# A change to a kernel

A Trainium2 kernel in raw Bass. Each change is traced through the code before it is run; then its result is given, and at the end why.

## The kernel

This version passes the check below. Parts that the changes do not touch are left out, as marked.

~~~python
from collections import namedtuple
from contextlib import ExitStack
import numpy as np
import concourse.bass as bass
from concourse import mybir
F32 = mybir.dt.float32
BF16 = mybir.dt.bfloat16
I32 = mybir.dt.int32
U32 = mybir.dt.uint32
ALU = mybir.AluOpType
ACT = mybir.ActivationFunctionType
AX = mybir.AxisListType
P = 128
B = 8
T = 256
D = 256
C = D // P
TT = T // P
N = B * T
H = 16
HU = 4
HT = P // 16
LW = P // H
CTX = 77
EPS = 1e-5
MASKED = -1e30
BANK = 512
W_COLS = 9984
DH16 = D // H
VA16 = DH16 + 1
XD = 64
XI = H * XD
# ... lines 33 to 42 left out
_WI = [2, 3, 1, 0, 2, 0]
_WJ = [3, 1, 2, 3, 0, 1]
def columns(parts):
    at, out = 0, {}
    for name, n in parts:
        out[name] = (at, n)
        at += n
# ... lines 50 to 59 stand in the diff
    columns(_XATT),
    columns([("w1", 8 * C * 256), ("w2", 8 * C * 256), ("gate_up", C * 512), ("down", C * 256), ("router", C * 9)]),
    columns(_MHA),
    columns(_XATT),
    columns([("keys", C * 1024), ("values", 8 * 256), ("sel", C * 16), ("route_scale", 1)]),
    columns(_MHA),
    columns(_MHA),
# ... lines 67 to 74 left out
def part(image, table, name, chunks=None):
    at, n = table[name]
    v = image[:, at:at + n]
    return v.rearrange("p (c n) -> p c n", c=chunks) if chunks else v
def tail_dve(nc, S, dve, meanwhile=None):
    for tt in range(TT):
        nc.vector.bn_stats(S.bst[:, tt, :], S.ysb[:, tt, :])
    dve.drain()
    for tt in range(TT):
        last = nc.vector.bn_aggr(S.mv[:, tt, :], S.bst[:, tt, :])
    last.then_inc(S.ln_stat, 1)
# ... lines 86 to 91 left out
    for tt in range(TT):
        last = nc.vector.tensor_scalar(S.yn[:, tt, :], S.ysb[:, tt, :], S.mv[:, tt, 0:1], S.rstd[:, tt:tt + 1],
                                       ALU.subtract, ALU.mult)
    last.then_inc(S.yn_ready_pe, 1)
    dve.drain().then_inc(S.yn_ready_pool, 1)
def pool_rstd(nc, S, pool):
    pool.wait_ge(S.ln_stat, 1)
    pool.sem_inc(S.ln_stat, -1)
    nc.gpsimd.tensor_scalar(S.rstd[:], S.mv[:, :, 1], EPS, None, ALU.add)
    pool.drain()
    nc.gpsimd.tensor_tensor(S.rstd[:], S.rstd[:], part(S.const, CONST, "neg_half")[:, 0:TT], ALU.pow)\
        .then_inc(S.ln_rstd, 1)
def tail_pool(nc, S, pool, b):
# ... lines 105 to 107 left out
    nc.gpsimd.tensor_copy(S.x_nat[:, bass.ds(b * TT, TT), :], S.yn[:]).then_inc(S.yn_free, 1)
def tail_pe(nc, S, pe, slot):
# ... lines 110 to 112 left out
        for tt in range(TT):
            last = nc.tensor.transpose(S.O[:, slot, (c * TT + tt) * P:(c * TT + tt + 1) * P],
                                       S.yn[:, tt, c * P:(c + 1) * P], S.ident)
    last.then_inc(S.yt_full, 1)
def tail_act(nc, S, act, slot, b):
    act.wait_ge(S.yt_full, 1)
    act.sem_inc(S.yt_full, -1)
# ... lines 120 to 122 left out
def pool_residual(nc, S, pool, b, bias=None):
# ... lines 124 to 129 left out
        for tt in range(TT):
            last = nc.gpsimd.tensor_tensor(S.xres[:, tt, :], S.x_nat[:, bass.ds(b * TT + tt, 1), :].rearrange("p a d -> p (a d)"), bias, ALU.add)
        last.then_inc(S.xres_ready, 1)
def dve_output(nc, S, dve, slot, meanwhile=None):
# ... lines 134 to 145 left out
def prefetch(nc, S, sp, k):
    if k < len(PACK):
        n = sum(w for _, w in PACK[k].values())
        sp.dma_start(S.arena[k % 2][:, 0:n], S.packs[k]).then_inc(S.weights_ready[k], 16)
def pe_units(nc, S, pe, n_units, scores, transposes, product, o_slot, beside, before=()):
# ... lines 151 to 201 left out
def attention16(nc, S, k, scale, mask=None, cross=False, out=True, geometry=False):
    W, TB = S.arena[k % 2], PACK[k]
# ... lines 204 to 215 left out
    with ExitStack() as ctx:
        def sb(name, shape, dt=F32):
            return ctx.enter_context(nc.sbuf_tensor(f"{name}_{k}", shape, dt))
# ... lines 219 to 222 left out
        prob_t = sb("prob_t", [P, 2, 2, TT, HU // 2, P])
        neg_max = sb("neg_max", [P, 2, 4])
        rec = sb("rec", [P, 2, 4])
        attn = sb("attn", [P, TT, D])
        attn_t = sb("attn_t", [P, TT, C, P])
# ... lines 228 to 244 left out
        block = ctx.enter_context(nc.Block())
# ... lines 246 to 263 left out
            def transposed(dst, w, x):
                for t in range(C):
                    for c in range(C):
                        last = nc.tensor.matmul(dst[:, t * T:t * T + x.shape[2]], w[:, c, t * P:(t + 1) * P], x[:, c, :],
                                                start=(c == 0), stop=(c == C - 1))
                return last
# ... lines 270 to 315 left out
            def queries():
                if not geometry:
                    pe.wait_ge(S.xc_ready, 32 if cross else 16)
                    pe.sem_inc(S.xc_ready, -(32 if cross else 16))
                pe.wait_ge(S.r_free[0], 1)
                pe.sem_inc(S.r_free[0], -1)
                transposed(S.R[:, 0, :], wq, S.xc[:, :, 1:1 + T]).then_inc(S.q_full, 1)
# ... lines 323 to 484 left out
            def exps(u):
                n = len(key_range(units[u][0])) * kn
                for t in range(HU):
                    last = nc.scalar.activation(prob[:, u % 2, t * n:(t + 1) * n], S.R[:, u % 2, t * n:(t + 1) * n], ACT.Exp,
                                                bias=neg_max[:, u % 2, t:t + 1])
                return last
# ... lines 491 to 598 left out
        def _(dve):
            dve.wait_ge(S.weights_ready[k], 16)
            bq = part(W, TB, "bq")
# ... lines 602 to 632 left out
            def queries():
# ... lines 634 to 641 left out
            own = part(S.const, CONST, "head").unsqueeze(2).to_broadcast([P, HT, key_tiles * kn])
            def keys():
                dve.wait_ge(S.k_full, 1)
                dve.sem_inc(S.k_full, -1)
                nc.vector.scalar_tensor_tensor(
                    k_own[:, 0, :, :], S.R[:, 1, 0:key_tiles * kn].unsqueeze(1).to_broadcast([P, HT, key_tiles * kn]),
                    part(W, TB, "bk")[:, 0:1], own, ALU.add, ALU.mult).then_inc(S.r_free[1], 1)
# ... lines 649 to 653 left out
            def values():
                dve.wait_ge(S.v_full, 1)
                dve.sem_inc(S.v_full, -1)
                bv = part(W, TB, "bv").rearrange("p (h d) -> p h d", h=H)
# ... lines 658 to 734 left out
            def output(meanwhile=None):
                if out:
                    dve_output(nc, S, dve, 0, meanwhile)
                else:
                    dve.drain()
                    dve.wait_ge(S.xres_ready, 1)
                    dve.sem_inc(S.xres_ready, -1)
# ... lines 742 to 759 left out
                nc.vector.tensor_scalar(bk_own[:], part(S.const, CONST, "head"), part(W, TB, "bk")[:, 1:2], None, ALU.mult)\
# ... lines 761 to 779 left out
        def _(pool):
            pool.wait_ge(S.weights_ready[k], 16)
            def roots():
                if geometry:
# ... lines 784 to 786 left out
                    nc.gpsimd.tensor_tensor(flat, flat, part(S.const, CONST, "half"), ALU.pow).then_inc(S.norm_root, 1)
            bias = part(W, TB, "bo") if out else None
            if geometry:
                pool.sem_inc(S.inc_free, 2)
                pool.wait_ge(S.x_ready, 32)
            roots()
            pool_residual(nc, S, pool, 0, bias)
            with pool.Fori(0, B - 1) as b:
                roots()
                tail_pool(nc, S, pool, b)
                pool_residual(nc, S, pool, b + 1, bias)
# ... lines 798 to 804 stand in the diff
def cross16(nc, S, k, scale):
    W, TB, M = S.arena[k % 2], PACK[k], S.marks
    used = sum(n for _, n in TB.values())
    NK = B * CTX
    with ExitStack() as ctx:
        def sb(name, shape, dt=F32):
            return ctx.enter_context(nc.sbuf_tensor(f"{name}_{k}", shape, dt))
        v2 = W[:, used:used + B * H * 32].rearrange("p (b h m) -> p b h m", b=B, h=H)
        k_pad = W[:, used + B * H * 32:used + B * H * 32 + 4 * NK].rearrange("p (c n) -> p c n", c=4)
        prob_t = sb("prob_t", [P, C, 4, 2, T])
        k_nat = prob_t[:, 0, :, :, :].rearrange("p j s q -> p (j s q)")[:, 0:2 * NK].rearrange("p (t n) -> p t n", t=C)
        q_pad = sb("q_pad", [P, 3, 4, T])
        neg_max = sb("neg_max", [P, TT, H])
        neg_t = sb("neg_t", [H, T])
        rec = sb("rec", [P, C * T])
        attn_t = sb("attn_t", [P, 2, C, T])
        xres = sb("xres_own", [P, 2, TT, D])
        ones2 = sb("ones2", [P, 2, 32])
        bq_s = sb("bq_s", [P, C])
        S_q, S_y, S_num, S_den = S.T[:, 0, :], S.T[:, 1, :], S.O[:, 0, :], S.O[:, 1, :]
        def bank(j):
            return S.R[:, j // 2, j % 2 * BANK:(j % 2 + 1) * BANK]
        block = ctx.enter_context(nc.Block())
        @block.sync
        def _(sp):
            def queries(b):
                sp.wait_ge(M.q_sb, b + 1)
                sp.dma_start(q_pad[0:112, b % 3, 1:4:2, :], q_pad[16:128, b % 3, 0:4:2, :]).then_inc(M.q_dma, 16)
            sp.wait_ge(M.pads, 1)
            queries(0)
            sp.wait_ge(M.k_sb, C)
            for s in range(2):
                for j in range(4):
                    sp.dma_start(k_pad[32 * j:32 * j + 16, s:4:2, :], k_nat[32 * j + 16 * s:32 * j + 16 * s + 16, :, :])\
                        .then_inc(M.k_dma, 16)
            prefetch(nc, S, sp, k + 1)
            for i in range(B):
                if i + 1 < B:
                    queries(i + 1)
                sp.wait_ge(M.neg_sb, i + 1)
                sp.wait_ge(M.q_dma, 16 * (i + 1))
                sp.dma_start(q_pad[16:128:32, i % 3, :, :], neg_t[:]).then_inc(M.neg_dma, 16)
# ... lines 847 to 849 left out
        def _(pe):
            wq, wk, wv, wo = (part(W, TB, name, C) for name in ("wq", "wk", "wv", "wo"))
            pe.wait_ge(S.weights_ready[k], 16)
            def queries(b):
                if b >= 2:
                    pe.wait_ge(M.neg_sb, b - 1)
# ... lines 856 to 859 left out
                last.then_inc(M.q_full, 1)
            def keys(t):
                for at, n in ((0, BANK), (BANK, NK - BANK)):
                    for c in range(C):
                        last = nc.tensor.matmul(S.R[:, t, at:at + n], wk[:, c, t * P:(t + 1) * P],
                                                S.ctx_t[:, c, at:at + n], start=(c == 0), stop=(c == C - 1))
                last.then_inc(M.k_full, 1)
            def values(pair):
# ... lines 868 to 875 left out
            def scores(b, qt):
# ... lines 877 to 892 left out
            def maxima_transposed(b):
                pe.wait_ge(M.max_done, 2 * b + 2)
                pe.wait_ge(M.q_sb, min(b + 2, B))
                for qt in range(TT):
                    last = nc.tensor.transpose(S_q[0:H, qt * P:(qt + 1) * P], neg_max[:, qt, :], S.ident)
                last.then_inc(M.neg_full, 1)
            def scores_t(b, t):
# ... lines 900 to 913 left out
            def product(b, t):
# ... lines 915 to 930 left out
            def output(b):
# ... lines 932 to 939 left out
            def transposed(b):
                pe.wait_ge(M.yn_ready, b + 1)
                for c in range(C):
                    for tt in range(TT):
                        last = nc.tensor.transpose(S_y[:, (c * TT + tt) * P:(c * TT + tt + 1) * P],
                                                   S.x_nat[:, b * TT + tt, c * P:(c + 1) * P], S.ident)
                last.then_inc(M.yt_full, 1)
# ... lines 947 to 983 left out
        def _(act):
            bk = part(W, TB, "bk")
            def queries(b):
                act.wait_ge(M.q_full, b + 1)
                for t in range(C):
                    last = nc.scalar.activation(q_pad[:, b % 3, 2 * t, :], S_q[:, t * T:(t + 1) * T], ACT.Identity,
                                                bias=bq_s[:, t:t + 1], scale=scale)
                last.then_inc(M.q_sb, 1)
            def exps(b, t):
                act.wait_ge(M.st_full, 2 * b + t + 1)
                nc.scalar.activation(prob_t[0:CTX, t, :, :, :].rearrange("p j s q -> p (j s q)"),
                                     S.R[0:CTX, :, :].rearrange("p a n -> p (a n)"), ACT.Exp).then_inc(M.exp_done, 1)
            def maxima(b):
                act.wait_ge(M.neg_full, b + 1)
                nc.scalar.activation(neg_t[:], S_q[0:H, 0:T], ACT.Copy).then_inc(M.neg_sb, 1)
            def transposed(b):
                act.wait_ge(M.yt_full, b + 1)
                nc.scalar.activation(S.x_t[:, :, b * T:(b + 1) * T], S_y.rearrange("p (c t) -> p c t", c=C), ACT.Copy)\
                    .then_inc(M.xt_done, 1)
# ... lines 1003 to 1026 left out
        def _(dve):
            bv = part(W, TB, "bv")
            def maxima(b, qt):
                dve.wait_ge(M.s_full, 2 * b + qt + 1)
                nc.vector.tensor_reduce(neg_max[:, qt, :].rearrange("p (j c) -> p j c", j=4),
                                        S.R[:].rearrange("p a (e n) -> p (a e) n", e=2)[:, :, 0:4 * CTX]
                                        .rearrange("p j (c n) -> p j c n", c=4), AX.X, ALU.max, negate=True)\
                    .then_inc(M.max_done, 1)
            def quotient(b):
                dve.wait_ge(M.pv_full, b + 1)
                nc.vector.reciprocal(rec[:], S_den)
                dve.drain()
                nc.vector.tensor_tensor(attn_t[:, b % 2, :, :].rearrange("p c t -> p (c t)"), S_num, rec[:], ALU.mult)\
                    .then_inc(M.attn_ready, 1)
            def residual(b):
                dve.wait_ge(M.y_full, b + 1)
                dve.wait_ge(M.xres_ready, b + 1)
# ... lines 1044 to 1050 left out
                last.then_inc(M.ln_stat, 1)
            def normalised(b):
                dve.wait_ge(M.rstd_ready, b + 1)
                for tt in range(TT):
                    last = nc.vector.tensor_scalar(S.x_nat[:, b * TT + tt, :], S.ysb[:, tt, :], S.mv[:, tt, 0:1],
                                                   S.rstd[:, tt:tt + 1], ALU.subtract, ALU.mult)
                last.then_inc(M.yn_ready, 1)
            dve.wait_ge(S.weights_ready[k], 16)
            nc.vector.tensor_scalar(bq_s[:], part(W, TB, "bq"), scale, None, ALU.mult).then_inc(M.setup, 1)
# ... lines 1060 to 1064 left out
            for pair in range(B // 2):
                dve.wait_ge(M.v_full, pair + 1)
                for s in range(2):
                    heads = S.O[0:CTX, pair % 2, :].rearrange("p (b g m) -> p b g m", b=2, m=32)[:, :, :, 16 * s:16 * s + 16]
                    bias = bv[0:CTX, :].rearrange("p (g m) -> p g m", m=32)[:, :, 16 * s:16 * s + 16]
                    for i in range(2):
                        last = nc.vector.tensor_tensor(v2[0:CTX, 2 * pair + i, s:H:2, 16 * s:16 * s + 16], heads[:, i, :, :], bias, ALU.add)
                last.then_inc(M.v_sb, 1)
# ... lines 1073 to 1087 left out
            settle(dve, M.xres_ready, B)
            settle(dve, M.rstd_ready, B)
        @block.gpsimd
        def _(pool):
            bo = part(W, TB, "bo")
            def residual(b):
                for tt in range(TT):
# ... lines 1095 to 1100 stand in the diff
            for b in range(B):
                pool.wait_ge(M.ln_stat, b + 1)
                nc.gpsimd.tensor_scalar(S.rstd[:], S.mv[:, :, 1], EPS, None, ALU.add)
                pool.drain()
                nc.gpsimd.tensor_tensor(S.rstd[:], S.rstd[:], part(S.const, CONST, "neg_half")[:, 0:TT], ALU.pow)\
                    .then_inc(M.rstd_ready, 1)
                if b + 2 < B:
                    residual(b + 2)
            settle(pool, M.ln_stat, B)
def perceiver(nc, S, k):
    W, TB = S.arena[k % 2], PACK[k]
# ... lines 1112 to 1119 left out
    with ExitStack() as ctx:
        def sb(name, shape, dt=F32):
            return ctx.enter_context(nc.sbuf_tensor(f"{name}_{k}", shape, dt))
# ... lines 1123 to 1133 left out
        prob_t = sb("prob_t", [P, 2, 2, 3, P])
        neg_max = sb("neg_max", [P, 2, 2])
        rec = sb("rec", [P, 2, 2])
        attn = sb("attn", [P, TT, XI])
        attn_t = sb("attn_t", [P, XI // P, T])
        block = ctx.enter_context(nc.Block())
# ... lines 1140 to 1154 left out
        def _(pe):
            wq, wkv, wo = part(W, TB, "wq", C), part(W, TB, "wkv", C), part(W, TB, "wo", XI // P)
            pe.wait_ge(S.weights_ready[k], 16)
# ... lines 1158 to 1166 left out
            def scores(u):
                qt, hp = units[u]
                for i in range(2):
                    last = nc.tensor.matmul(S.R[:, u % 2, i * BANK:i * BANK + XK],
                                            q_t[XD * i:XD * (i + 1), hp, qt * P:(qt + 1) * P],
                                            k_t[XD * i:XD * (i + 1), hp, :], start=True, stop=True)
                return last
# ... lines 1174 to 1184 left out
            def product(u):
# ... lines 1186 to 1203 left out
            def queries(j):
# ... lines 1205 to 1217 left out
            def keys(first):
# ... lines 1219 to 1226 left out
            def values():
# ... lines 1228 to 1248 left out
            def output():
# ... lines 1250 to 1292 left out
        def _(act):
            act.wait_ge(S.weights_ready[k], 16)
            def exps(u):
                for i in range(2):
                    last = nc.scalar.activation(prob[:, u % 2, i, :], S.R[:, u % 2, i * BANK:i * BANK + XK], ACT.Exp,
                                                bias=neg_max[:, u % 2, i:i + 1])
                return last
# ... lines 1300 to 1384 left out
            def queries(j):
                dve.wait_ge(S.q_full, 1)
                dve.sem_inc(S.q_full, -1)
                nc.vector.tensor_scalar(q_t[:, 4 * j:4 * j + 4, :].rearrange("p i t -> p (i t)"), S.R[:, j, :],
                                        XD ** -0.5, None, ALU.mult).then_inc(S.r_free[j], 1)
# ... lines 1390 to 1443 left out
            nc.gpsimd.tensor_tensor(crs[:], crs[:], part(S.const, CONST, "neg_half")[:, 0:len(LC)], ALU.pow).then_inc(S.ctx_rstd, 1)
# ... lines 1445 to 1452 left out
    for tt in range(B * TT):
# ... lines 1454 to 1459 left out
    for tt in range(NT):
        nc.vector.max(top[:, tt, :], prob[:, tt, :])
    dve.drain()
    for tt in range(NT):
# ... lines 1464 to 1479 left out
def moe_silu(nc, S, k):
    W, TB = S.arena[k % 2], PACK[k]
    E, FC, NT = 8, 2, B * TT
    with ExitStack() as ctx:
        def sb(name, shape, dt=F32):
            return ctx.enter_context(nc.sbuf_tensor(f"{name}_{k}", shape, dt))
# ... lines 1486 to 1497 left out
        block = ctx.enter_context(nc.Block())
        @block.sync
        def _(sp):
            prefetch(nc, S, sp, k + 1)
# ... lines 1502 to 1640 left out
        def _(pool):
            with pool.Fori(0, B) as b:
                tail_pool(nc, S, pool, b)
def moe_relu(nc, S, k):
    W, TB = S.arena[k % 2], PACK[k]
    E, EH, CHOSEN, NT = 16, 64, 4, B * TT
    HC = E * EH // P
    with ExitStack() as ctx:
        def sb(name, shape, dt=F32):
            return ctx.enter_context(nc.sbuf_tensor(f"{name}_{k}", shape, dt))
# ... lines 1651 to 1659 left out
        block = ctx.enter_context(nc.Block())
        @block.sync
        def _(sp):
            sync_x(nc, S, sp, 0)
            prefetch(nc, S, sp, k + 1)
            with sp.Fori(1, B) as b:
                sync_x(nc, S, sp, b)
            sp.wait_ge(S.xc_free, 1)
# ... lines 1668 to 1776 left out
        def _(pool):
            with pool.Fori(0, B) as b:
                tail_pool(nc, S, pool, b)
def int8_product(nc, S, k):
    W, TB = S.arena[k % 2], PACK[k]
    with ExitStack() as ctx:
        def sb(name, shape, dt=F32):
            return ctx.enter_context(nc.sbuf_tensor(f"{name}_{k}", shape, dt))
# ... lines 1785 to 1794 left out
        block = ctx.enter_context(nc.Block())
        @block.sync
        def _(sp):
            prefetch(nc, S, sp, k + 1)
# ... lines 1799 to 1896 left out
        def _(pool):
            with pool.Fori(0, B) as b:
                tail_pool(nc, S, pool, b)
def selective_scan(nc, S, k):
    W, TB = S.arena[k % 2], PACK[k]
# ... lines 1902 to 1906 left out
        def sb(name, shape, dt=F32):
            return ctx.enter_context(nc.sbuf_tensor(f"{name}_{k}", shape, dt))
# ... lines 1909 to 1917 left out
        block = ctx.enter_context(nc.Block())
# ... lines 1919 to 2074 left out
def moe_capacity(nc, S, k, out):
    W, TB = S.arena[k % 2], PACK[k]
# ... lines 2077 to 2084 left out
        def sb(name, shape, dt=F32):
            return ctx.enter_context(nc.sbuf_tensor(f"{name}_{k}", shape, dt))
# ... lines 2087 to 2104 left out
        bst = sb("bst", [P, NT, 6])
        mv = sb("mv", [P, NT, 2])
        rstd = sb("rstd", [P, NT])
        zeros = sb("zeros", [P, 5 * D])
# ... lines 2109 to 2114 left out
        block = ctx.enter_context(nc.Block())
# ... lines 2116 to 2384 left out
            nc.gpsimd.tensor_tensor(rstd[:], rstd[:], part(S.const, CONST, "neg_half"), ALU.pow).then_inc(S.ln_rstd, 1)
class Shared:
    pass
def decoder(nc, dram, layers=range(12)):
    with ExitStack() as ctx:
        S = Shared()
        def sb(name, shape, dt=F32):
            return ctx.enter_context(nc.sbuf_tensor(name, shape, dt))
        def sem(name):
            return ctx.enter_context(nc.semaphore(name))
        def sems(name, n=2):
            return [sem(f"{name}{i}") for i in range(n)]
        S.s_full = sem("s_full")
        S.max_ready = sem("max_ready")
        S.p_ready = sem("p_ready")
        S.t_full = sem("t_full")
        S.t_full_act = sem("t_full_act")
        S.pt_ready = sem("pt_ready")
        S.o_full = sem("o_full")
        S.q_full = sem("q_full")
        S.k_full = sem("k_full")
        S.k_full_act = sem("k_full_act")
        S.v_full = sem("v_full")
        S.v_full_act = sem("v_full_act")
        S.h_full = sem("h_full")
        S.h_full_up = sem("h_full_up")
        S.y_full = sem("y_full")
        S.at_full = sem("at_full")
        S.yt_full = sem("yt_full")
        S.ln_stat = sem("ln_stat")
        S.ln_rstd = sem("ln_rstd")
        S.yn_ready_pe = sem("yn_ready_pe")
        S.yn_ready_pool = sem("yn_ready_pool")
        S.yn_free = sem("yn_free")
        S.x_ready = sem("x_ready")
        S.xres_ready = sem("xres_ready")
        S.xres_free = sem("xres_free")
        S.xc_ready = sem("xc_ready")
        S.xc_free = sem("xc_free")
        S.setup_act = sem("setup_act")
        S.setup_dve = sem("setup_dve")
        S.nat_full = sem("nat_full")
        S.nat_full_act = sem("nat_full_act")
        S.line_ready = sem("line_ready")
        S.lt_full = sem("lt_full")
        S.inc_full = sem("inc_full")
        S.k_nat_ready = sem("k_nat_ready")
        S.lr_full = sem("lr_full")
        S.lines_sb = sem("lines_sb")
        S.inc_free = sem("inc_free")
        S.inc_ready = sem("inc_ready")
        S.mem_ready = sem("mem_ready")
        S.gate_exp = sem("gate_exp")
        S.norm_sum = sem("norm_sum")
        S.norm_root = sem("norm_root")
        S.ctx_ready = sem("ctx_ready")
        S.ctx_stat = sem("ctx_stat")
        S.ctx_rstd = sem("ctx_rstd")
        S.ctx_norm_ready = sem("ctx_norm_ready")
        S.ctx_nt_ready = sem("ctx_nt_ready")
        S.lat_ready = sem("lat_ready")
        S.lat_t_ready = sem("lat_t_ready")
        S.k_sb = sem("k_sb")
        S.hid_free = sem("hid_free")
        S.h_ready = sem("h_ready")
        S.sg_ready = sem("sg_ready")
        S.sh_ready = sem("sh_ready")
        S.scan_w = sem("scan_w")
        S.scan_w_pe = sem("scan_w_pe")
        S.scan_w_act = sem("scan_w_act")
        S.scan_w_pool = sem("scan_w_pool")
        S.scan_w_free = sem("scan_w_free")
        S.diag_ready = sem("diag_ready")
        S.state_ready = sem("state_ready")
        S.state_used = sem("state_used")
        S.xp_ready = sem("xp_ready")
        S.decay_ready = sem("decay_ready")
        S.decay_free = sem("decay_free")
        S.zeros_ready = sem("zeros_ready")
        S.slots_clear = sem("slots_clear")
        S.to_ready = sem("to_ready")
        S.to_free = sem("to_free")
        S.scattered = sem("scattered")
        S.dispatched = sem("dispatched")
        S.combined = sem("combined")
        S.gathered = sems("gathered", 4)
        S.ye_free = sem("ye_free")
        S.ye_ready = sem("ye_ready")
        S.out_stored = sem("out_stored")
        S.r_free = sems("r_free")
        S.t_free = sems("t_free")
        S.o_free = sems("o_free")
        S.ew_ready = sems("ew_ready")
        S.ew_free = sems("ew_free")
        S.xe_ready = sems("xe_ready")
        S.xe_free = sems("xe_free")
        S.ye_stored = sems("ye_stored")
        S.weights_ready = sems("weights_ready", len(PACK))
        S.marks = Marks(*[sem(f"a_{name}") for name in Marks._fields])
        loaded = ctx.enter_context(nc.semaphore("loaded"))
        set_up = ctx.enter_context(nc.semaphore("set_up"))
        S.x_nat = sb("x_nat", [P, B * TT, D])
# ... lines 2487 to 2493 stand in the diff
        S.xres = sb("xres", [P, TT, D])
        S.ysb = sb("ysb", [P, TT, D])
        S.yn = sb("yn", [P, TT, D])
        S.bst = sb("bst", [P, TT, 6])
        S.mv = sb("mv", [P, TT, 2])
        S.rstd = sb("rstd", [P, TT])
        S.ident = part(S.const, CONST, "ident")
        S.ident_b = ident_b[:]
        S.R = ctx.enter_context(nc.psum_tensor("R", [P, 2, 2 * BANK], F32))
        S.T = ctx.enter_context(nc.psum_tensor("T", [P, 2, BANK], F32))
        S.O = ctx.enter_context(nc.psum_tensor("O", [P, 2, BANK], F32))
# ... lines 2505 to 2508 left out
        with nc.Block() as block:
            @block.sync
            def _(sp):
                sp.dma_start(S.x_t[:], dram["x_t"].rearrange("(c p) n -> p c n", p=P)).then_inc(loaded, 16)
                sp.dma_start(S.const[:], dram["const"]).then_inc(loaded, 16)
                prefetch(nc, S, sp, layers[0])
                sp.dma_start(S.x_nat[:], dram["x"].rearrange("(t p) d -> p t d", p=P)).then_inc(S.x_ready, 16)
# ... lines 2516 to 2521 left out
                sp.sem_inc(S.yn_free, 2)
                sp.wait_ge(loaded, 32)
                if layers[0] != 0:
                    sp.wait_ge(S.x_ready, 32)
            @block.vector
            def _(dve):
                nc.vector.memset(S.xc[:], 0.0).then_inc(set_up, 1)
# ... lines 2529 to 2534 stand in the diff
            lambda k: attention16(nc, S, k, DH16 ** -0.5, mask="causal", geometry=True),
            lambda k: perceiver(nc, S, k),
            lambda k: moe_silu(nc, S, k),
# ... lines 2538 to 2544 stand in the diff
            lambda k: cross16(nc, S, k, DH16 ** -0.5),
            lambda k: moe_capacity(nc, S, k, dram["out"]),
        ]
        for k in layers:
            build[k](k)
        if layers[-1] != 11:
            with nc.Block() as block:
                @block.sync
                def _(sp):
                    sp.dma_start(dram["out"].rearrange("(t p) d -> p t d", p=P), S.x_nat[:]).then_inc(loaded, 16)
                    sp.wait_ge(loaded, 48)
def pack_inputs(i):
    f = np.float32
    def mat(w):
        w = np.asarray(w)
        return w.reshape(-1, P, w.shape[1]).transpose(1, 0, 2).reshape(P, -1)
    def cols(v):
        return np.asarray(v).reshape(C, P).T
    def rep(v):
        v = np.asarray(v).reshape(1, -1)
# ... lines 2565 to 2574 stand in the diff
        return np.concatenate([mat(e) for e in np.asarray(w)], 1)
    a = "L0_attn_"
    qkv, qkv_b, geo = np.asarray(i[a + "qkv_w"]), np.asarray(i[a + "qkv_b"]), np.asarray(i[a + "kv_geo_w"])
    cat = lambda *x: np.concatenate(x, 1)
    w1w, w2w, w1r, w2r = (i[a + n] for n in ("w1_write", "w2_write", "w1_read", "w2_read"))
    packs = [
        [mat(qkv[:, :D]), cols(qkv_b[:D]), mat(cat(qkv[:, D:], geo)), rep(qkv_b[D:]),
         mat(cat(lines(w1w, _WI), lines(w1w, _WJ))), mat(cat(lines(w2w, _WJ), lines(w2w, _WI))),
# ... lines 2583 to 2604 left out
    for t in range(DI // P):
        r = slice(t * P, (t + 1) * P)
        r2 = slice(DI + t * P, DI + (t + 1) * P)
        scan.append(cat(mat(win[r].T), mat(win[r2].T), mat(wg[r].T), col(b_in[r]), col(b_in[r2]), col(bg[r]),
                        np.asarray(i[s + "A_log"])[r], np.asarray(i[s + "B_mat"])[r], rep(np.asarray(i[s + "C_mat"])[0]),
                        col(np.asarray(i[s + "D_vec"])[r])))
    x, c = np.asarray(i["x"]).reshape(N, D), np.asarray(i["ctx_1024"]).reshape(B * CTX, D)
    p, j = np.arange(P)[:, None], np.arange(P)[None, :]
    steps = P + p - np.arange(2 * P)[None, :]
# ... lines 2614 to 2620 stand in the diff
               "w2": np.concatenate([mat(e) for e in np.asarray(i["L3_ffn_w2"])], 0)}
    return {n: np.ascontiguousarray(v, dtype=f) for n, v in arrays.items()}
def kernel(**inputs):
    import concourse.bacc as bacc
    from concourse.bass_utils import run_bass_kernel_spmd
    nc = bacc.Bacc("TRN2", target_bir_lowering=False, num_devices=1)
    arrays = pack_inputs(inputs)
# ... lines 2628 to 2632 left out
~~~

## The check

Each version is built for the chip and then run in the instruction-level simulator with its race detector on. The run must end, and the outputs must be finite and agree with the reference within bounds. A version can fail by a data race, a semaphore race, a deadlock, NaN or inf, wrong values, a read of memory that it has not written, or a refusal by the build. The simulator fills memory that was never written with NaN and refuses most reads of bytes that still belong to an earlier tile. The race detector takes semaphore waits and drains, with what follows from them, as order. Queue order serves between TensorE's matmuls and transposes, except in the row-tile case below; on another engine it does not order a compute instruction's write after an earlier compute instruction's read, whatever the distance. It also counts as data races, when nothing orders them, two engines on one PSUM bank and 32-partition quadrant, reads included; two matmuls from different row tiles of one tiling mode into one bank and quadrant; and two Pool instructions in which different Q7 cores both read or both write the same 16 partitions, the cores being counted from each operand's start partition. A wait on an engine's compute instruction covers its earlier compute instructions. Most reads of SBUF or PSUM bytes last written under another tensor's name are refused, padding included.

## Change 1, to the kernel above

~~~diff
--- before.py
+++ after.py
@@ -50,10 +50,11 @@
     return out
 CONST = columns([("ident", 128), ("causal", 128), ("causal_t", 128), ("block", 128), ("tri", 128), ("ones", 128),
                  ("steps", 256), ("past", 256), ("iota", 16), ("neg_half", 16), ("half", 64), ("row", 1),
-                 ("head", HT), ("line_head", H)])
+                 ("head", HT), ("line_head", H), ("even", 1), ("odd", 1)])
 _XATT = [("wq", C * XI), ("wkv", C * 2 * XI), ("wo", (XI // P) * D),
          ("ctx_w", D), ("ctx_b", D), ("lat_w", D), ("lat_b", D)]
-_MHA = [("wq", C * D), ("wk", C * D), ("wv", C * D), ("wo", C * D), ("bq", C), ("bk", C), ("bv", D), ("bo", D)]
+_MHA = [("wq", C * D), ("wk", C * D), ("wv", C * D), ("wo", C * D), ("bq", C), ("bk", C), ("bv", D), ("bo", D),
+        ("bk_even", C), ("bk_odd", C)]
 PACK = [
     columns([("wq", C * D), ("bq", C), ("nat", C * 1024), ("nat_b", 512), ("write1", C * 192), ("write2", C * 192),
              ("read", C * 384), ("wo", C * D), ("bo", D), ("mem_scale", H), ("decay", H), ("kv_gate", 1)]),
@@ -798,7 +799,7 @@
             tail_pool(nc, S, pool, B - 1)
 Marks = namedtuple("Marks", "setup pads v_sb v_full k_full k_sb k_dma q_full q_sb q_dma s_full max_done neg_full neg_sb "
                             "neg_dma st_full exp_done pv_full attn_ready y_full yn_ready yt_full xt_done ln_stat "
-                            "rstd_ready xres_ready")
+                            "rstd_ready xres_ready y_read")
 def settle(engine, mark, total):
     engine.wait_ge(mark, total)
     engine.sem_inc(mark, -total)
@@ -1095,6 +1096,370 @@
                     last = nc.gpsimd.tensor_tensor(xres[:, b % 2, tt, :], S.x_nat[:, b * TT + tt, :], bo, ALU.add)
                 last.then_inc(M.xres_ready, 1)
             nc.gpsimd.memset(k_pad, 1.0).then_inc(M.pads, 1)
+            pool.wait_ge(S.weights_ready[k], 16)
+            residual(0)
+            residual(1)
+            for b in range(B):
+                pool.wait_ge(M.ln_stat, b + 1)
+                nc.gpsimd.tensor_scalar(S.rstd[:], S.mv[:, :, 1], EPS, None, ALU.add)
+                pool.drain()
+                nc.gpsimd.tensor_tensor(S.rstd[:], S.rstd[:], part(S.const, CONST, "neg_half")[:, 0:TT], ALU.pow)\
+                    .then_inc(M.rstd_ready, 1)
+                if b + 2 < B:
+                    residual(b + 2)
+            settle(pool, M.ln_stat, B)
+def causal16(nc, S, k, scale):
+    W, TB, M = S.arena[k % 2], PACK[k], S.marks
+    used = sum(n for _, n in TB.values())
+    with ExitStack() as ctx:
+        def sb(name, shape, dt=F32):
+            return ctx.enter_context(nc.sbuf_tensor(f"{name}_{k}", shape, dt))
+        q_pad = W[:, used:used + 3 * 4 * T].rearrange("p (b c n) -> p b c n", b=3, c=4)
+        k_pad = W[:, used + 12 * T:used + 24 * T].rearrange("p (b c n) -> p b c n", b=3, c=4)
+        prob_t = sb("prob_t", [P, 3, 4 * BANK])
+        v2 = sb("v2", [P, 2, TT, H, 32])
+        k_nat = sb("k_nat", [P, C, T])
+        neg_max = sb("neg_max", [P, TT, H])
+        neg_t = sb("neg_t", [H, T])
+        rec = sb("rec", [P, C * T])
+        attn_t = sb("attn_t", [P, 2, C, T])
+        xres = sb("xres_own", [P, 2, TT, D])
+        ones2 = sb("ones2", [P, 2, 32])
+        bq_s = sb("bq_s", [P, C])
+        S_q, S_y, S_num, S_den = S.T[:, 0, :], S.T[:, 1, :], S.O[:, 0, :], S.O[:, 1, :]
+        def bank(j):
+            return S.R[:, j // 2, j % 2 * BANK:(j % 2 + 1) * BANK]
+        def exps_of(kt, t, j, s):
+            if kt == 0:
+                return prob_t[:, t, j * BANK + s * T:j * BANK + (s + 1) * T]
+            return prob_t[:, 2, j * BANK + (2 * t + s) * P:j * BANK + (2 * t + s + 1) * P]
+        block = ctx.enter_context(nc.Block())
+        @block.sync
+        def _(sp):
+            def keys(b):
+                sp.wait_ge(M.k_sb, b + 1)
+                sp.dma_start(k_pad[0:112, b % 3, 1:4:2, :], k_nat[16:128, :, :]).then_inc(M.k_dma, 16)
+            def queries(b):
+                sp.wait_ge(M.q_sb, b + 1)
+                sp.dma_start(q_pad[0:112, b % 3, 1:4:2, :], q_pad[16:128, b % 3, 0:4:2, :]).then_inc(M.q_dma, 16)
+            sp.wait_ge(M.pads, 1)
+            keys(0)
+            queries(0)
+            prefetch(nc, S, sp, k + 1)
+            for i in range(B + 1):
+                if i >= 1:
+                    sp.wait_ge(M.neg_sb, i)
+                    sp.wait_ge(M.q_dma, 16 * i)
+                    sp.dma_start(q_pad[16:128:32, (i - 1) % 3, :, :], neg_t[:]).then_inc(M.neg_dma, 16)
+                if i + 1 < B:
+                    keys(i + 1)
+                    queries(i + 1)
+            settle(sp, M.pads, 1)
+        @block.tensor
+        def _(pe):
+            wq, wk, wv, wo = (part(W, TB, name, C) for name in ("wq", "wk", "wv", "wo"))
+            causal, causal_t = S.masks[:, 0, :], S.masks[:, 2, :]
+            def queries(b, t):
+                if t == 0:
+                    pe.wait_ge(M.k_sb, min(b + 1, B))
+                for c in range(C):
+                    last = nc.tensor.matmul(S_q[:, t * T:(t + 1) * T], wq[:, c, t * P:(t + 1) * P],
+                                            S.x_t[:, c, b * T:(b + 1) * T], start=(c == 0), stop=(c == C - 1))
+                if t == C - 1:
+                    last.then_inc(M.q_full, 1)
+            def keys(b):
+                if b >= 1:
+                    pe.wait_ge(M.q_sb, b)
+                for t in range(C):
+                    for c in range(C):
+                        last = nc.tensor.matmul(S_q[:, t * T:(t + 1) * T], wk[:, c, t * P:(t + 1) * P],
+                                                S.x_t[:, c, b * T:(b + 1) * T], start=(c == 0), stop=(c == C - 1))
+                last.then_inc(M.k_full, 1)
+            def values(b):
+                if b >= 1:
+                    pe.wait_ge(M.neg_sb, b)
+                for tt in range(TT):
+                    for c in range(C):
+                        last = nc.tensor.matmul(S_y[:, tt * D:(tt + 1) * D], S.x_t[:, c, b * T + tt * P:b * T + (tt + 1) * P],
+                                                wv[:, c, :], start=(c == 0), stop=(c == C - 1))
+                last.then_inc(M.v_full, 1)
+            def scores(b, f):
+                if f == 0:
+                    pe.wait_ge(M.q_dma, 16 * (b + 1))
+                    pe.wait_ge(M.k_dma, 16 * (b + 1))
+                    if b == 1:
+                        pe.wait_ge(M.max_done, 3)
+                    elif b > 1:
+                        pe.wait_ge(M.exp_done, 3 * (b - 1))
+                elif b == 0:
+                    pe.wait_ge(M.max_done, f)
+                else:
+                    pe.wait_ge(M.exp_done, 3 * (b - 1) + f)
+                qt = min(f, 1)
+                n = (qt + 1) * P
+                for i, c in enumerate(range(4) if f == 0 else (2 * f - 2, 2 * f - 1)):
+                    for j in range(4):
+                        nc.tensor.matmul(bank(j)[:, i * n:(i + 1) * n], q_pad[32 * j:32 * j + 16, b % 3, c, qt * P:(qt + 1) * P],
+                                         k_pad[32 * j:32 * j + 16, b % 3, c, 0:n], start=True, stop=False, skip_group_check=True)
+                m = BANK // n
+                for j in range(4):
+                    last = nc.tensor.matmul(bank(j).rearrange("p (m n) -> p m n", m=m)[:, :, n - P:n], S.ident_b,
+                                            causal.unsqueeze(1).to_broadcast([P, m, P]), start=False, stop=True,
+                                            skip_group_check=True)
+                last.then_inc(M.s_full, 1)
+            def maxima_transposed(b):
+                pe.wait_ge(M.max_done, 3 * b + 3)
+                if b >= 3:
+                    pe.wait_ge(M.y_read, b - 2)
+                else:
+                    pe.wait_ge(M.v_sb, b + 1)
+                for qt in range(TT):
+                    last = nc.tensor.transpose(S_y[0:H, qt * P:(qt + 1) * P], neg_max[:, qt, :], S.ident)
+                last.then_inc(M.neg_full, 1)
+            def scores_t(b, f):
+                if f == 0:
+                    pe.wait_ge(M.neg_dma, 16 * (b + 1))
+                if b + 1 < B:
+                    pe.wait_ge(M.max_done, 3 * (b + 1) + f + 1)
+                else:
+                    pe.wait_ge(M.exp_done, 3 * b + f)
+                kt = f // 2
+                n = (TT - kt) * P
+                for i, c in enumerate(range(4) if f == 2 else (2 * f, 2 * f + 1)):
+                    for j in range(4):
+                        nc.tensor.matmul(bank(j)[:, i * n:(i + 1) * n], k_pad[32 * j:32 * j + 17, b % 3, c, kt * P:(kt + 1) * P],
+                                         q_pad[32 * j:32 * j + 17, b % 3, c, kt * P:T], start=True, stop=False,
+                                         skip_group_check=True)
+                m = BANK // n
+                for j in range(4):
+                    last = nc.tensor.matmul(bank(j).rearrange("p (m n) -> p m n", m=m)[:, :, 0:P], S.ident_b,
+                                            causal_t.unsqueeze(1).to_broadcast([P, m, P]), start=False, stop=True,
+                                            skip_group_check=True)
+                last.then_inc(M.st_full, 1)
+            def product(b, t, kt):
+                if kt == 0:
+                    pe.wait_ge(M.exp_done, 3 * b + t + 1)
+                    if t == 0:
+                        pe.wait_ge(M.v_sb, b + 1)
+                        if b >= 1:
+                            pe.wait_ge(M.attn_ready, b)
+                else:
+                    pe.wait_ge(M.exp_done, 3 * b + 3)
+                at = slice(t * T + kt * P, (t + 1) * T)
+                for s in range(2):
+                    for j in range(4):
+                        nc.tensor.matmul(S_num[32 * j:32 * j + 32, at], v2[:, b % 2, kt, 8 * t + 2 * j + s, :], exps_of(kt, t, j, s),
+                                         start=(kt == 0 and s == 0), stop=(kt == 1 and s == 1), skip_group_check=True)
+                for s in range(2):
+                    for j in range(4):
+                        last = nc.tensor.matmul(S_den[32 * j:32 * j + 32, at], ones2[:, s, :], exps_of(kt, t, j, s),
+                                                start=(kt == 0 and s == 0), stop=(kt == 1 and s == 1), skip_group_check=True)
+                if kt == 1 and t == 1:
+                    last.then_inc(M.pv_full, 1)
+            def output(b):
+                pe.wait_ge(M.attn_ready, b + 1)
+                if b >= 1:
+                    pe.wait_ge(M.xt_done, b)
+                if b + 3 < B:
+                    pe.wait_ge(M.v_sb, b + 4)
+                for tt in range(TT):
+                    for t in range(C):
+                        last = nc.tensor.matmul(S_y[:, tt * D:(tt + 1) * D], attn_t[:, b % 2, t, tt * P:(tt + 1) * P], wo[:, t, :],
+                                                start=(t == 0), stop=(t == C - 1))
+                last.then_inc(M.y_full, 1)
+            def transposed(b):
+                pe.wait_ge(M.yn_ready, b + 1)
+                if b + 4 < B:
+                    pe.wait_ge(M.v_sb, b + 5)
+                for c in range(C):
+                    for tt in range(TT):
+                        last = nc.tensor.transpose(S_y[:, (c * TT + tt) * P:(c * TT + tt + 1) * P],
+                                                   S.x_nat[:, b * TT + tt, c * P:(c + 1) * P], S.ident)
+                last.then_inc(M.yt_full, 1)
+            pe.wait_ge(S.weights_ready[k], 16)
+            keys(0)
+            queries(0, 0)
+            queries(0, 1)
+            keys(1)
+            for i in range(B + 4):
+                now, before, older = i < B, 0 <= i - 1 < B, 0 <= i - 2 < B
+                if now:
+                    scores(i, 0)
+                if older:
+                    product(i - 2, 0, 1)
+                    product(i - 2, 1, 1)
+                if i + 1 < B:
+                    queries(i + 1, 0)
+                if before:
+                    scores_t(i - 1, 0)
+                if now:
+                    values(i)
+                    scores(i, 1)
+                if before:
+                    product(i - 1, 0, 0)
+                if 0 <= i - 4 < B:
+                    transposed(i - 4)
+                if before:
+                    scores_t(i - 1, 1)
+                if 0 <= i - 3 < B:
+                    output(i - 3)
+                if now:
+                    scores(i, 2)
+                if before:
+                    product(i - 1, 1, 0)
+                if i + 1 < B:
+                    queries(i + 1, 1)
+                if before:
+                    scores_t(i - 1, 2)
+                if i + 2 < B:
+                    keys(i + 2)
+                if now:
+                    maxima_transposed(i)
+            settle(pe, M.k_sb, B)
+            settle(pe, M.k_dma, 16 * B)
+            settle(pe, M.v_sb, B)
+            settle(pe, M.q_sb, B)
+            settle(pe, M.q_dma, 16 * B)
+            settle(pe, M.max_done, 3 * B)
+            settle(pe, M.neg_sb, B)
+            settle(pe, M.neg_dma, 16 * B)
+            settle(pe, M.exp_done, 3 * B)
+            settle(pe, M.attn_ready, B)
+            settle(pe, M.y_read, B)
+            settle(pe, M.yn_ready, B)
+            settle(pe, M.xt_done, B)
+        @block.scalar
+        def _(act):
+            bk_even, bk_odd = part(W, TB, "bk_even"), part(W, TB, "bk_odd")
+            even, odd = part(S.const, CONST, "even"), part(S.const, CONST, "odd")
+            def keys(b):
+                act.wait_ge(M.k_full, b + 1)
+                if b >= 1:
+                    act.wait_ge(M.k_dma, 16 * b)
+                for t in range(C):
+                    nc.scalar.activation(k_nat[:, t, :], S_q[:, t * T:(t + 1) * T], ACT.Identity, bias=bk_odd[:, t:t + 1], scale=odd)
+                for t in range(C):
+                    last = nc.scalar.activation(k_pad[:, b % 3, 2 * t, :], S_q[:, t * T:(t + 1) * T], ACT.Identity,
+                                                bias=bk_even[:, t:t + 1], scale=even)
+                last.then_inc(M.k_sb, 1)
+            def queries(b):
+                act.wait_ge(M.q_full, b + 1)
+                for t in range(C):
+                    last = nc.scalar.activation(q_pad[:, b % 3, 2 * t, :], S_q[:, t * T:(t + 1) * T], ACT.Identity,
+                                                bias=bq_s[:, t:t + 1], scale=scale)
+                last.then_inc(M.q_sb, 1)
+            def exps(b, f):
+                act.wait_ge(M.st_full, 3 * b + f + 1)
+                nc.scalar.activation(prob_t[:, f, :], S.R[:].rearrange("p a n -> p (a n)"), ACT.Exp).then_inc(M.exp_done, 1)
+            def maxima(b):
+                act.wait_ge(M.neg_full, b + 1)
+                nc.scalar.activation(neg_t[:], S_y[0:H, 0:T], ACT.Copy).then_inc(M.neg_sb, 1)
+            def transposed(b):
+                act.wait_ge(M.yt_full, b + 1)
+                nc.scalar.activation(S.x_t[:, :, b * T:(b + 1) * T], S_y.rearrange("p (c t) -> p c t", c=C), ACT.Copy)\
+                    .then_inc(M.xt_done, 1)
+            act.wait_ge(S.weights_ready[k], 16)
+            act.wait_ge(M.setup, 1)
+            keys(0)
+            queries(0)
+            for i in range(B + 4):
+                if 0 <= i - 1 < B:
+                    maxima(i - 1)
+                if i + 1 < B:
+                    keys(i + 1)
+                if 0 <= i - 1 < B:
+                    exps(i - 1, 0)
+                if 0 <= i - 4 < B:
+                    transposed(i - 4)
+                if 0 <= i - 1 < B:
+                    exps(i - 1, 1)
+                if i + 1 < B:
+                    queries(i + 1)
+                if 0 <= i - 1 < B:
+                    exps(i - 1, 2)
+            settle(act, M.setup, 1)
+            settle(act, M.q_full, B)
+            settle(act, M.k_full, B)
+            settle(act, M.st_full, 3 * B)
+            settle(act, M.neg_full, B)
+            settle(act, M.yt_full, B)
+        @block.vector
+        def _(dve):
+            bv = part(W, TB, "bv").rearrange("p (g m) -> p g m", m=32)
+            def maxima(b, f):
+                dve.wait_ge(M.s_full, 3 * b + f + 1)
+                n = P if f == 0 else T
+                neg = neg_max[:, min(f, 1), :].rearrange("p (j c) -> p j c", j=4)
+                nc.vector.tensor_reduce(neg if f == 0 else neg[:, :, 2 * f - 2:2 * f],
+                                        S.R[:].rearrange("p a (e c n) -> p (a e) c n", e=2, n=n), AX.X, ALU.max, negate=True)\
+                    .then_inc(M.max_done, 1)
+            def values(b):
+                dve.wait_ge(M.v_full, b + 1)
+                for s in range(2):
+                    for tt in range(TT):
+                        last = nc.vector.tensor_tensor(
+                            v2[:, b % 2, tt, s:H:2, 16 * s:16 * s + 16],
+                            S_y.rearrange("p (t g m) -> p t g m", t=TT, m=32)[:, tt, :, 16 * s:16 * s + 16],
+                            bv[:, :, 16 * s:16 * s + 16], ALU.add)
+                last.then_inc(M.v_sb, 1)
+            def quotient(b):
+                dve.wait_ge(M.pv_full, b + 1)
+                nc.vector.reciprocal(rec[:], S_den)
+                dve.drain()
+                nc.vector.tensor_tensor(attn_t[:, b % 2, :, :].rearrange("p c t -> p (c t)"), S_num, rec[:], ALU.mult)\
+                    .then_inc(M.attn_ready, 1)
+            def residual(b):
+                dve.wait_ge(M.y_full, b + 1)
+                dve.wait_ge(M.xres_ready, b + 1)
+                nc.vector.tensor_tensor(S.ysb[:], S_y.rearrange("p (t d) -> p t d", t=TT), xres[:, b % 2, :, :], ALU.add)\
+                    .then_inc(M.y_read, 1)
+                dve.drain()
+                for tt in range(TT):
+                    nc.vector.bn_stats(S.bst[:, tt, :], S.ysb[:, tt, :])
+                dve.drain()
+                for tt in range(TT):
+                    last = nc.vector.bn_aggr(S.mv[:, tt, :], S.bst[:, tt, :])
+                last.then_inc(M.ln_stat, 1)
+            def normalised(b):
+                dve.wait_ge(M.rstd_ready, b + 1)
+                for tt in range(TT):
+                    last = nc.vector.tensor_scalar(S.x_nat[:, b * TT + tt, :], S.ysb[:, tt, :], S.mv[:, tt, 0:1],
+                                                   S.rstd[:, tt:tt + 1], ALU.subtract, ALU.mult)
+                last.then_inc(M.yn_ready, 1)
+            dve.wait_ge(S.weights_ready[k], 16)
+            nc.vector.tensor_scalar(bq_s[:], part(W, TB, "bq"), scale, None, ALU.mult).then_inc(M.setup, 1)
+            nc.vector.memset(ones2[:], 0.0)
+            nc.vector.memset(v2[:], 0.0)
+            dve.drain()
+            for s in range(2):
+                nc.vector.memset(ones2[:, s, 16 * s:16 * s + 16], 1.0)
+            for i in range(B + 4):
+                if 0 <= i - 4 < B:
+                    normalised(i - 4)
+                if i < B:
+                    maxima(i, 0)
+                if 0 <= i - 2 < B:
+                    quotient(i - 2)
+                if i < B:
+                    values(i)
+                    maxima(i, 1)
+                    maxima(i, 2)
+                if 0 <= i - 3 < B:
+                    residual(i - 3)
+            settle(dve, M.v_full, B)
+            settle(dve, M.s_full, 3 * B)
+            settle(dve, M.pv_full, B)
+            settle(dve, M.y_full, B)
+            settle(dve, M.xres_ready, B)
+            settle(dve, M.rstd_ready, B)
+        @block.gpsimd
+        def _(pool):
+            bo = part(W, TB, "bo")
+            def residual(b):
+                for tt in range(TT):
+                    last = nc.gpsimd.tensor_tensor(xres[:, b % 2, tt, :], S.x_nat[:, b * TT + tt, :], bo, ALU.add)
+                last.then_inc(M.xres_ready, 1)
+            nc.gpsimd.memset(k_pad[96:128, :, 1:4:2, :], 1.0).then_inc(M.pads, 1)
             pool.wait_ge(S.weights_ready[k], 16)
             residual(0)
             residual(1)
@@ -2487,7 +2852,7 @@
         S.x_t = sb("x_t", [P, C, N])
         S.ctx_t = sb("ctx_t", [P, C, B * CTX])
         S.const = sb("const", [P, sum(n for _, n in CONST.values())])
-        S.masks = sb("masks", [P, 2, P], BF16)
+        S.masks = sb("masks", [P, 3, P], BF16)
         ident_b = sb("ident_b", [P, P], BF16)
         S.arena = [sb(f"arena{i}", [P, W_COLS]) for i in range(2)]
         S.xc = sb("xc", [P, C, 1 + T])
@@ -2529,6 +2894,7 @@
                 dve.wait_ge(loaded, 32)
                 nc.vector.tensor_copy(S.masks[:, 0, :], part(S.const, CONST, "causal"))
                 nc.vector.tensor_copy(S.masks[:, 1, :], part(S.const, CONST, "block"))
+                nc.vector.tensor_copy(S.masks[:, 2, :], part(S.const, CONST, "causal_t"))
                 nc.vector.tensor_copy(S.ident_b, S.ident)
                 dve.drain().then_inc(set_up, 1)
         build = [
@@ -2538,7 +2904,7 @@
             lambda k: attention16(nc, S, k, DH16 ** -0.5, mask="block", out=False),
             lambda k: perceiver(nc, S, k),
             lambda k: moe_relu(nc, S, k),
-            lambda k: attention16(nc, S, k, D ** -0.5, mask="causal"),
+            lambda k: causal16(nc, S, k, D ** -0.5),
             lambda k: cross16(nc, S, k, DH16 ** -0.5),
             lambda k: int8_product(nc, S, k),
             lambda k: selective_scan(nc, S, k),
@@ -2565,10 +2931,12 @@
         return np.broadcast_to(v, (P, v.shape[1]))
     def lines(w, order):
         return np.asarray(w).reshape(D, H, 4)[:, :, order].reshape(D, 96)
+    even = np.arange(P)[:, None] // DH16 % 2 == 0
     def mha(wq, bq, wk, bk, wv, bv, wo=None, bo=None):
         none = np.zeros((D, D), f)
         return [mat(wq), mat(wk), mat(wv), mat(none if wo is None else wo), cols(bq), cols(bk), rep(bv),
-                rep(np.zeros(D, f) if bo is None else bo)]
+                rep(np.zeros(D, f) if bo is None else bo),
+                np.where(even, cols(bk), 1.0), np.where(even, 1.0, cols(bk))]
     def xatt(p, w1, b1, w2, b2):
         return [mat(i[p + "Wq"]), mat(i[p + "Wkv"]), mat(i[p + "Wo"]), rep(i[w1]), rep(i[b1]), rep(i[w2]), rep(i[b2])]
     def experts(w):
@@ -2614,7 +2982,7 @@
     const = cat(np.eye(P), np.where(j <= p, 0, MASKED), np.where(p <= j, 0, MASKED), np.where(p // 64 == j // 64, 0, MASKED),
                 (p <= j) * 1.0, np.ones((P, P)), np.maximum(steps, 0), (steps > 0) * 1.0, rep(np.arange(16)),
                 np.full((P, 16), -0.5), np.full((P, 64), 0.5), p * 1.0,
-                (p // DH16 == np.arange(HT)) * 1.0, (p // LW == np.arange(H)) * 1.0)
+                (p // DH16 == np.arange(HT)) * 1.0, (p // LW == np.arange(H)) * 1.0, even * 1.0, ~even * 1.0)
     arrays = {f"pack{n}": cat(*parts) for n, parts in enumerate(packs)}
     arrays |= {"x": x, "x_t": x.T, "ctx": c, "ctx_t": c.T, "scan": np.concatenate(scan, 0), "const": const,
                "w1": np.concatenate([mat(e) for e in np.asarray(i["L3_ffn_w1"])], 0),
~~~

### Trace

1. Hunks in order.
- CONST gains columns "even" and "odd", filled with `even * 1.0, ~even * 1.0`.
- `_MHA` gains `bk_even`, `bk_odd`; its width goes from 2564 to 2568 columns (4·512+2+2+256+256+4).
- `Marks` gains `y_read`.
- New `causal16`: `q_pad` and `k_pad` in the arena behind the weights; PSUM S_q=T0, S_y=T1, S_num=O0, S_den=O1, R banks 0–3; counting marks.
- `S.masks` grows to 3 planes; plane 2 is a bf16 copy of `causal_t`.
- Layer 6 calls `causal16`.
- `mha` packs the two new bias columns.

2. Space. `causal16` arena: 2568+24·256=8712 ≤ 9984. `cross16` arena: 2568+4096+2464=9128 ≤ 9984. Local tiles in floats: 6144+2048+512+32+256+512+1024+1024+64+2=11618, about 45.4 KiB. `cross16` holds 4096+3072+32+256+512+1024+1024+64+2=10082. Shared: x_nat 4096, x_t 4096, ctx_t 1232, const about 1400, arenas 19968, xc 514, xres/ysb/yn 1536, about 32900 floats or 129 KiB. The total of about 175 KiB lies under 208.

3. First writers of q_pad. `queries` on ACT writes chunks 0 and 2 on all partitions. The DMA writes chunks 1 and 3 on partitions 0..111. The neg DMA writes partitions 16, 48, 80, 112 of all chunks. Reads cover 32j..32j+16; for j=3 that is 96..112, with 112 from the neg DMA after `pe.wait_ge(M.neg_dma, ...)`. The q DMA source reads chunks 0 and 2 only. Every read byte has a writer.

4. First writers of k_pad. Even chunks: `scale=even, bias=bk_even` give 1.0 on odd 16-groups, so row 32j+16 is 1. Odd chunks: partition p takes `k_nat[p+16]`; row 32j+16 comes from an even group of k_nat, 0·x+1=1. Row 112 comes from the memset of 96..127, which overlaps the DMA on 96..111; `sp.wait_ge(M.pads, 1)` orders them. The memset operand starts at partition 96, a quadrant start, in a single Pool instruction.

5. Head mapping. Chunk c=2t+s, row group j is head 8t+2j+s. `neg_max` column index is 4j+c; after the transpose, neg_t row 4j+c lands on partition 32j+16, chunk c. `product` uses `8*t+2*j+s` with exps slot s (f=t, c=2t+s) and slot 2t+s for kt=1. Consistent.

6. PSUM flags in `scores`. Each matmul has `start=True`, output on 128 partitions of bank(j). The Trainium skill, page "PSUM — Partial Sum Buffer", states that a first matmul clears the written-bits of the whole bank on the quadrants it writes, and that a later matmul without the flag overwrites where the bit is clear. For f=0, i=0..3 write columns 0:128 up to 384:512; after i=3 only columns 384:512 keep their bits. Does the mask matmul then add? It has `start=False` over all four slots `[:, :, n-P:n]`. On slot 3 it adds the mask. On slots 0..2 the bits are clear, so it overwrites the scores with 0 or −1e30. For f=1,2 (n=256): i=1 clears slot 0's bits, and columns 128:256 are overwritten.

7. Effect in `scores`. The maxima become 0 for c=0..2 at qt=0, a wrong but finite shift that softmax would tolerate by itself.

8. `scores_t` has the same form: `start=True` for each i. For f=0,1, slot 0 columns 0:128 lose their scores to `causal_t`; for f=2, slots 0..2 do. Exp then gives 1 or 0: uniform causal weights on the diagonal block for those heads. Finite and wrong.

9. `product` flags. PE order for batch b: (0,0) and (1,0) in trip b+1, then (0,1) and (1,1) in trip b+2. (1,0) has `start=True` at s=0 on quadrant j of S_num and clears the bits of t=0's columns 0:256. (0,1) at s=0 has `start=False` on columns 128:256, so it overwrites the kt=0 partial sum, in S_num and S_den alike. Queries 128..255 of heads 0..7 lose keys 0..127. The denominator: s=0 overwrites with the sums on rows 0..15 and zeros on rows 16..31, s=1 adds; the diagonal term keeps it positive, so no NaN follows unless a mismatched maximum underflows or overflows, which scale 1/16 makes unlikely. Wrong values again.

10. S_q hazards. PE: keys(0), queries(0,0) waits k_sb≥1, keys(1) waits q_sb≥1, queries(i+1,0) waits k_sb≥i+2, keys(i+2) waits q_sb≥i+2. queries(·,1) follows in the same bank before ACT reads, since q_full comes after it. Closed.

11. S_y hazards. values(i) waits neg_sb≥i. Before it, output(i−4) was read by residual(i−4); maxima_transposed(i−1) waited y_read≥i−3, which covers it. transposed(i−4) waits v_sb≥i+1 for i<8. output(i−3) waits xt_done≥i−3. maxima_transposed(i) waits y_read≥i−2. At i=8, transposed(4) follows maxima_transposed(7), read by ACT maxima(7); scores_t(7,0) waited neg_dma≥128, behind neg_sb≥8. transposed(b) after residual(b) is covered by yn_ready≥b+1. Closed.

12. R hazards. scores(i,0) waits exp_done≥3(i−1), the last exp of batch i−2. scores_t(i−1,f) waits max_done≥3i+f+1. scores(i,f) waits exp_done≥3(i−1)+f. For b=7 the exp waits apply. Different row tiles j write different banks; the mask matmul is full-size mode. Closed.

13. SBUF reuse. neg_t: ACT maxima(b) after neg DMA(b−1); neg_full≥b+1 follows scores_t(b−1,0), which waited on neg_dma. k_nat: `act.wait_ge(M.k_dma, 16 * b)`. prob_t[2]: exps(b,2) follows scores_t(b,2), issued after product(b−1,·,1). v2 slot: values(b) follows v_full≥b+1, after product(b−2,1,1). neg_max: maxima(i+1,0) follows s_full after maxima_transposed(i). x_t of batch b is rewritten four trips after its reads. ysb: residual(b+1) writes after normalised(b) reads; quotient's drain in between covers this up to trip 9; in trip 10, y_full≥8 follows output(7), which waited xt_done≥7, behind yn_ready≥7. Closed.

14. DMA semaphores. k DMA(b+1) waits k_sb≥b+2, behind k_dma≥16(b+1). q DMA(i+1) is issued after `q_dma ≥ 16*i`, so q DMA(i) must be done: at i=0 the wait is skipped. queries(1) waits q_sb≥2; ACT queries(1) needs q_full≥2, from PE queries(1,1), after scores(0,0) waited q_dma≥16. Ordered. For later i, `16*i` covers q(i−1) only, but the same PE chain, scores(i,0) before queries(i+1,1), covers q(i). Closed.

15. Settles. k_dma, q_dma and neg_sb are decremented by PE after ACT's and SP's last waits through neg_dma≥128 and k_sb≥8. Totals match the increments. No wait cycle appeared in trips 0, 1, 4, 8.

16. Weighing. The synchronisation closes on the printed lines. `skip_group_check=True` is set on the interleaved groups, and what it does in the builder is not printed. The simulator follows the written-bits, so the overwrites of steps 8 and 9 occur on every schedule and stay finite. The forecast is wrong values.

Verdict before the run: it gives wrong values (chance of passing: 12 in 100).

### Result

The version failed with a data race.

~~~text
RaceCondition: Serialization hazard (Pool instruction with Q7 core 0 writing SBUF partitions 96-111 then Pool instruction with Q7 core 6 writing SBUF partitions 96-111): the earlier instruction is Pool instruction #225 and engine Pool is only synchronized with Pool instructions through #224 when the current instruction issues; two Q7 cores both reading, or both writing, the same 16 SBUF partitions at the same time can corrupt data and hang the Pool engine (seen on trn2 hardware). Make the Pool engine wait for the earlier instruction's completion before it issues the current one.
Earlier instruction:
I-9653 :  PL Memset out=[dt.float32@arena0_set+964360:[[9984, 32], [512, 6], [1, 256]]] mode=Const constant=1065353216  update:S[a_pads]++1
Current instruction:
I-9655 :  PL TensorTensor wait:S[weights_ready6]>=16 out=[dt.float32@xres_own_6_set:[[1024, 128], [1, 256]]] in=[dt.float32@x_nat_set:[[4096, 128], [1, 256]], dt.float32@arena0_set+2308:[[9984, 128], [1, 256]]] op=AluOpType.add 
~~~

## Trying a fix

The earlier instruction, I-9653, is the `nc.gpsimd.memset` on `k_pad[96:128, :, 1:4:2, :]` in `causal16`. Pool cores count from the operand's start partition, so core 0 writes partitions 96-111. The current one, I-9655, is the first `tensor_tensor` of `residual(0)`, from partition 0, where core 6 writes 96-111. Between them stands only the wait on `weights_ready6`, which does not cover Pool #225. Step 4 accepted the memset as a single instruction and did not compare it with the next one. Both must give the same core the same partitions, or Pool must wait. Starting the memset at partition 0 does the former, as in `cross16`. The added ones lie in the same odd chunks, and `sp.wait_ge(M.pads, 1)` already orders the DMA that overwrites them on partitions 0..111. The other printed Pool operands in `causal16` start at partition 0.

~~~diff
--- before.py
+++ after.py
@@ -1460,5 +1460,5 @@
                     last = nc.gpsimd.tensor_tensor(xres[:, b % 2, tt, :], S.x_nat[:, b * TT + tt, :], bo, ALU.add)
                 last.then_inc(M.xres_ready, 1)
-            nc.gpsimd.memset(k_pad[96:128, :, 1:4:2, :], 1.0).then_inc(M.pads, 1)
+            nc.gpsimd.memset(k_pad[:, :, 1:4:2, :], 1.0).then_inc(M.pads, 1)
             pool.wait_ge(S.weights_ready[k], 16)
             residual(0)
~~~

The memset and `residual(0)` now give partitions 96-111 to the same core 6, so the reported pair is gone. Space and counts stay the same; ACT writes only even chunks, and the odd-chunk DMA waits for `pads`. The open risk is the accumulation flags of steps 6 to 9: if `start=True` clears the bits of the whole bank in these interleaved groups, scores and partial sums are overwritten and wrong values show next. Chance of passing: 45 in 100.

The patched version gave wrong values.

~~~text
output 0 (8, 256, 256): relative error 2.969e-02 (under 2e-2 is asked for); farthest at (4, 64, 44): -0.20944610238075256 for 0.7515246868133545
~~~

### A second try, on top of the first

The race is gone; the first try's cause held, and the fault it hid now shows, as steps 8 and 9 foresaw. Output 0 is finite, with relative error 2.969e-02 against 2e-2. In `scores` and `scores_t` every slot i has `start=True`, which clears the bits of its whole bank. The later `start=False` mask matmul adds only on the last slot and overwrites scores in the earlier ones. In `product`, (1,0) clears t=0's bits, so (0,1) overwrites the kt=0 sums in `S_num` and `S_den`. One start per bank and quadrant, on the first matmul, can serve all slots: later slots find clear bits, overwrite and set them, and then accumulate. Hence i == 0 in the score functions and t == 0 in both `product` groups. The `S_q` and `S_y` groups finish before the next start.

~~~diff
--- before.py
+++ after.py
@@ -1201,5 +1201,5 @@
                     for j in range(4):
                         nc.tensor.matmul(bank(j)[:, i * n:(i + 1) * n], q_pad[32 * j:32 * j + 16, b % 3, c, qt * P:(qt + 1) * P],
-                                         k_pad[32 * j:32 * j + 16, b % 3, c, 0:n], start=True, stop=False, skip_group_check=True)
+                                         k_pad[32 * j:32 * j + 16, b % 3, c, 0:n], start=(i == 0), stop=False, skip_group_check=True)
                 m = BANK // n
                 for j in range(4):
@@ -1229,5 +1229,5 @@
                     for j in range(4):
                         nc.tensor.matmul(bank(j)[:, i * n:(i + 1) * n], k_pad[32 * j:32 * j + 17, b % 3, c, kt * P:(kt + 1) * P],
-                                         q_pad[32 * j:32 * j + 17, b % 3, c, kt * P:T], start=True, stop=False,
+                                         q_pad[32 * j:32 * j + 17, b % 3, c, kt * P:T], start=(i == 0), stop=False,
                                          skip_group_check=True)
                 m = BANK // n
@@ -1250,9 +1250,9 @@
                     for j in range(4):
                         nc.tensor.matmul(S_num[32 * j:32 * j + 32, at], v2[:, b % 2, kt, 8 * t + 2 * j + s, :], exps_of(kt, t, j, s),
-                                         start=(kt == 0 and s == 0), stop=(kt == 1 and s == 1), skip_group_check=True)
+                                         start=(t == 0 and kt == 0 and s == 0), stop=(kt == 1 and s == 1), skip_group_check=True)
                 for s in range(2):
                     for j in range(4):
                         last = nc.tensor.matmul(S_den[32 * j:32 * j + 32, at], ones2[:, s, :], exps_of(kt, t, j, s),
-                                                start=(kt == 0 and s == 0), stop=(kt == 1 and s == 1), skip_group_check=True)
+                                                start=(t == 0 and kt == 0 and s == 0), stop=(kt == 1 and s == 1), skip_group_check=True)
                 if kt == 1 and t == 1:
                     last.then_inc(M.pv_full, 1)
~~~

Slots cover disjoint columns and each bank is filled afresh after its first start, so scores gain their mask and all four `product` calls of a batch sum both key tiles. Batches do not interleave in `S_num` or `S_den`. No semaphore, space or order changes. The remaining risk is a second arithmetic slip, since head mapping, bias columns and masks were only checked by reading, or a simulator rule for the bits that differs. Chance of passing: 88 in 100.

The patched version passed the check.

The run confirms the two patches together; the version was not run on a chip. Both cure their faults without adding a wait, and nothing of the change is given up. The wider memset writes extra ones, which the DMA overwrites on partitions 0..111. The four `start` edits, in three hunks, were run only together, so none is proven alone, and how much of 2.969e-02 each caused stays open. Neither try rests on left-out lines.

## Why change 1 failed

The check's rule decides the first fault: two Pool instructions may not have different Q7 cores both reading or both writing the same 16 partitions unordered, cores being counted from each operand's start partition. The two operands lie in different tensors; the shared partitions decide. In `cross16`, `memset(k_pad, 1.0)` starts at partition 0, so each group of 16 partitions keeps its core.

For the second fault the rule is that of step 6, applied in steps 8 and 9: a start clears the written-bits of its whole bank on the quadrants it writes, so a group left open there is overwritten and not added to.

The message reports corruption and hangs on trn2. The Trainium skill, "GPSIMD Engine Reference", agrees that consecutive Pool instructions are no barrier between cores.

The trace in hindsight. Step 4 closed with "The memset operand starts at partition 96, a quadrant start, in a single Pool instruction." It checked the memset against the k DMA and did not set it beside its neighbour on Pool, the add in `residual(0)`. Step 16's "The synchronisation closes on the printed lines" is therefore false. The sums of step 2 recount correctly.

The `start` flags of steps 6 to 9 are a second, real fault. With the memset alone mended, the run gave finite wrong values, as steps 8, 9 and 16 forecast. The race was reported first and hid this fault, so the verdict's failure kind was right for the values and wrong for the first message.

To carry over. When a change adds a Pool instruction, number the Q7 cores from each operand's start partition, for it and for the Pool instructions not yet ordered against it. Where different cores both read or both write the same 16 partitions, even in different tensors, look for a drain or a wait on the earlier instruction. A race can hide wrong values: where several accumulation groups are open in one bank and quadrant, keep them on disjoint columns and let only the first matmul issued there start, or zero the region first and let none start.
